# A change to a kernel

A Trainium2 kernel in raw Bass. Each change is traced through the code before it is run; then its result is given, and at the end why.

## The inputs

From the reference program:

~~~python
kernel_name = 'mk_adaln_attn_ffn_d2_seqx_r8_8de148'
~~~

The reference program's inputs, by name, type and shape:

~~~text
x: float32 [16, 128, 128]
cond_1024: float32 [16, 128]
L0_attn_key: float32 [256, 2, 128]
L0_attn_value: float32 [256, 2, 128]
L0_attn_in_proj_weight: float32 [384, 128]
L0_attn_out_weight: float32 [128, 128]
L0_cond2_weight_matrix: float32 [256, 128]
L0_cond2_W_proj: float32 [128, 128]
L0_cond2_b_proj: float32 [128]
L0_ffn_W_fc: float32 [512, 128]
L0_ffn_b_fc: float32 [512]
L0_ffn_A_fc: float32 [16, 128]
L0_ffn_B_fc: float32 [512, 16]
L0_ffn_W_proj: float32 [128, 512]
L0_ffn_b_proj: float32 [128]
L0_ffn_A_proj: float32 [16, 512]
L0_ffn_B_proj: float32 [128, 16]
L1_cond_Wx: float32 [128, 128]
L1_cond_Wh: float32 [128, 128]
L1_cond_b: float32 [128]
L1_attn_w_a: float32 [128, 128]
L1_attn_w_x: float32 [128, 128]
L1_attn_w_out: float32 [128, 64]
L1_attn_mat_v_real: float32 [64, 64]
L1_attn_mat_v_imag: float32 [64, 64]
L1_attn_last_hidden_real: float32 [64]
L1_attn_last_hidden_imag: float32 [64]
L1_cond2_Wxz: float32 [128, 128]
L1_cond2_bxz: float32 [128]
L1_cond2_Whz: float32 [128, 128]
L1_cond2_bhz: float32 [128]
L1_cond2_Wxr: float32 [128, 128]
L1_cond2_bxr: float32 [128]
L1_cond2_Whr: float32 [128, 128]
L1_cond2_bhr: float32 [128]
L1_cond2_Wxh: float32 [128, 128]
L1_cond2_bxh: float32 [128]
L1_cond2_Whh: float32 [128, 128]
L1_cond2_bhh: float32 [128]
L1_cond2_Whq: float32 [128, 128]
L1_cond2_bhq: float32 [128]
L1_ffn_Win: float32 [128, 64]
L1_ffn_bin_: float32 [64]
L1_ffn_W1: float32 [64, 16]
L1_ffn_b1: float32 [64, 16]
L1_ffn_W2: float32 [64, 16]
L1_ffn_b2: float32 [64]
L1_ffn_Wout: float32 [64, 128]
L1_ffn_bout: float32 [128]
~~~

## The kernel

This version passes the check below. Parts that the changes do not touch are left out, as marked.

~~~python
from contextlib import ExitStack
import numpy as np
import concourse.bass as bass
import concourse.mybir as mybir
F32 = mybir.dt.float32
F16 = mybir.dt.float16
BF16 = mybir.dt.bfloat16
I32 = mybir.dt.int32
ACT = mybir.ActivationFunctionType
ALU = mybir.AluOpType
AX = mybir.AxisListType
B, T, D = 16, 128, 128
TOK = B * T
NH, HD = 16, 8
F = 512
FB = F // 128
R = 16
NI = 64
NK = 8
CT = 8
CH = CT * B
NCH = T // CT
TILE = 512
NT = TOK // TILE
HB = B // 2
NEWTON_PER_CHUNK = 3
RSQRT_MAGIC = float(0x5f3759df)
RSQRT_STEPS = 3
QMAX = 127.0
ROUND = 12582912.0
def bc(ap, axis, n):
    v = ap.unsqueeze(axis)
    return v.to_broadcast(list(v.shape[:axis]) + [n] + list(v.shape[axis + 1:]))
def build(nc, d, out):
    with ExitStack() as ctx:
        def sb(name, shape, dt=F32):
            return ctx.enter_context(nc.sbuf_tensor(name, shape, dt))
        def sem(name):
            return ctx.enter_context(nc.semaphore(name))
        psum = ctx.enter_context(nc.psum_tensor("psum", [128, 8, 512], F32))
        bank = [psum[:, i, :] for i in range(8)]
        x_all = sb("x_all", [128, TOK])
        cond = sb("cond", [128, B])
        w_qkv = sb("w_qkv", [128, 3, 128])
        w_o = sb("w_o", [128, 128])
        ident = sb("ident", [128, 128])
        ones = sb("ones", [128, 128])
        kmask = sb("kmask", [128, 8])
        vmask = sb("vmask", [128, 8])
        rep_f = sb("rep_f", [128, CT, 128])
        rep = sb("rep", [128, CT, 128], BF16)
        c2_w = sb("c2_w", [128, 3, 128])
        c2_b = sb("c2_b", [128, 1])
        w_ff = sb("w_ff", [128, 2, F])
# ... lines 55 to 76 left out
        b_y = sb("b_y", [128, 1])
        prod = sb("prod", [128, NT, TILE])
        wts = sb("wts", [128, TOK])
        smax = sb("smax", [128, NT, TILE // B])
        ssum = sb("ssum", [128, NT, TILE // B])
        srec = sb("srec", [128, NT, TILE // B])
        qin = sb("qin", [128, 2, CH])
        q_par = sb("q_par", [128, 2, 2, CH])
# ... lines 85 to 90 left out
        pshift = sb("pshift", [128, NH, 16])
        probs = sb("probs", [128, NH, 16])
        psumr = sb("psumr", [128, NH])
        prec = sb("prec", [128, NH])
# ... lines 95 to 164 left out
        ld_w, ld_u, ld_att, ld_ff, ld_v, ld_rec, ld_l1 = (
            sem(n) for n in ("ld_w", "ld_u", "ld_att", "ld_ff", "ld_v", "ld_rec", "ld_l1"))
        ld_x = [sem("ld_x" + str(t)) for t in range(NT)]
        zeros_set, rep_set, q_setup, h0_set, s_div = (sem(n) for n in ("zeros_set", "rep_set", "q_setup", "h0_set", "s_div"))
        (c_prod, c_sum, c_max, c_sub, c_exp, c_tot, c_rec, c_wts) = (
# ... lines 170 to 172 left out
        (u_1, u_g, u_2, u_w, n_sq, n_fro, n_neg, n_sum, n_rec, n_x0) = (sem(n) for n in (
            "u_1", "u_g", "u_2", "u_w", "n_sq", "n_fro", "n_neg", "n_sum", "n_rec", "n_x0"))
        (s_qin, s_qkv, s_qpar, s_kbd, s_v1, s_v2, s_vs, s_vrep, s_vbd, s_sc, s_pmax, s_psub, s_exp, s_psum, s_prec,
         s_pt, s_ptb, s_pv, s_att, s_attt, s_attc, s_o, s_res) = (sem(n) for n in (
             "s_qin", "s_qkv", "s_qpar", "s_kbd", "s_v1", "s_v2", "s_vs", "s_vrep", "s_vbd", "s_sc", "s_pmax",
             "s_psub", "s_exp", "s_psum", "s_prec", "s_pt", "s_ptb", "s_pv", "s_att", "s_attt", "s_attc", "s_o",
             "s_res"))
        (n_t, n_d, n_x, n_ev) = (sem(n) for n in ("n_t", "n_d", "n_x", "n_ev"))
        (f_lg, f_lgc, f_fc, f_ge, f_pr, f_x) = (sem(n) for n in ("f_lg", "f_lgc", "f_fc", "f_ge", "f_pr", "f_x"))
        (split_w, split_b, split_c, r_mm, r_h16, r_h, r_low) = (
            sem(n) for n in ("split_w", "split_b", "split_c", "r_mm", "r_h16", "r_h", "r_low"))
# ... lines 184 to 194 left out
        def _(sp):
            sp.dma_start(w_ff[:, :, :], d["w_ff"]).then_inc(ld_w, 16)
            sp.dma_start(ident[:, :], d["ident"]).then_inc(ld_w, 16)
            for t in range(NT):
                at = slice(TILE * t, TILE * t + TILE)
                sp.dma_start(x_all[:, at], d["x"][:, at]).then_inc(ld_x[t], 16)
# ... lines 201 to 206 left out
            for dst, src in ((w_rnn[:, :], "w_rnn"), (w_ax[:, :, :], "w_ax"),
# ... lines 208 to 212 left out
                sp.dma_start(dst, d[src]).then_inc(ld_l1, 16)
            with sp.Fori(0, NCH // 2) as p:
                sp.wait_ge(q_x, p + 1)
                sp.dma_start(out[:, bass.ds(p * 2 * CH, 2 * CH)],
                             x_all[:, bass.ds(p * 2 * CH, 2 * CH)]).then_inc(stored, 16)
            sp.wait_ge(stored, 16 * (NCH // 2))
        W_LOADS, U_LOADS, ATT_LOADS, FF_LOADS, V_LOADS, L1_LOADS = 16 * 2, 16 * 3, 16 * 5, 16 * 3, 16 * 2, 16 * 17
        @block.gpsimd
        def _(pool):
# ... lines 222 to 224 left out
            pool.memset(vinv_r[:, :], 0.0).then_inc(zeros_set, 1)
            pool.memset(g_out[:, :, :, :], 0.0).then_inc(zeros_set, 1)
            pool.memset(vinv_i[:, :], 0.0).then_inc(zeros_set, 1)
            pool.memset(s_end[:, :, :], 0.0).then_inc(zeros_set, 1)
            pool.wait_ge(ld_att, ATT_LOADS)
            pool.tensor_copy(rep[:, :, :], rep_f[:, :, :]).then_inc(rep_set, 1)
            pool.wait_ge(ld_rec, 16)
            pool.tensor_copy(w_hi[:, :, :], w_rec[:, :, :]).then_inc(split_w, 1)
            pool.wait_ge(split_w, 1)
            pool.tensor_tensor(w_lo[:, :, :], w_rec[:, :, :], w_hi[:, :, :], ALU.subtract).then_inc(split_w, 1)
            pool.wait_ge(ld_w, W_LOADS)
            pool.wait_ge(ld_l1, L1_LOADS)
            pool.wait_ge(split_w, 2)
            for i, half in enumerate((slice(0, 64), slice(64, 128))):
                if i:
                    pool.wait_ge(w2_set, 1)
                pool.tensor_tensor(w2_d[half, :, :], bc(ident[half, half], 1, NK), bc(w2[half, :], 2, 64),
                                   ALU.mult).then_inc(w2_set, 1)
            pool.wait_ge(w2_set, 2)
            pool.memset(ones_b[:, :], 1.0).then_inc(split_b, 1)
            pool.tensor_copy(b_s[:, 0, :, :], b_in4[:, :, :]).then_inc(split_b, 1)
            pool.wait_ge(split_b, 2)
            pool.tensor_tensor(b_r1[:, :, :], b_in4[:, :, :], b_s[:, 0, :, :], ALU.subtract).then_inc(split_b, 1)
            pool.wait_ge(split_b, 3)
            pool.tensor_copy(b_s[:, 1, :, :], b_r1[:, :, :]).then_inc(split_b, 1)
            pool.wait_ge(split_b, 4)
            pool.tensor_tensor(b_s[:, 2, :, :], b_r1[:, :, :], b_s[:, 1, :, :], ALU.subtract).then_inc(split_b, 1)
        ZEROS = 7
        FFN_AT = ({0: (1,), 1: (2,), 2: (3, 4), 3: (5, 6), 4: (7,)}, {5: (0,)})
        RELU_AT = ({0: (5,), 1: (6,), 3: (7,)}, {4: (0,), 5: (1, 2), 6: (3, 4)})
        def gate(w, par):
            return bank[2 * par + w % 2][:, CH * (w // 2):CH * (w // 2) + CH]
        @block.tensor
        def _(pe):
            pe.wait_ge(zeros_set, 1)
            pe.wait_ge(ld_w, W_LOADS)
            pe.wait_ge(w_max, 1)
            pe.matmul(bank[6][0:2, 0:128], wmax[:, :], ident[:, :], start=True, stop=True).then_inc(w_row, 1)
            pe.wait_ge(w_diag, 1)
            pe.matmul(bank[6][:, 128:130], ones[0:2, :], wdiag[:, :], start=True, stop=True).then_inc(w_spread, 1)
            pe.wait_ge(ld_u, U_LOADS)
            pe.matmul(bank[5][:, 0:B], c2_w[:, 0, :], cond[:, :], start=True, stop=True).then_inc(u_1, 1)
            pe.wait_ge(u_g, 1)
            pe.matmul(bank[5][:, B:2 * B], c2_w[:, 1, :], u_c2[:, :], start=True, stop=True).then_inc(u_2, 1)
            pe.wait_ge(n_fro, 1)
            pe.matmul(bank[7][:, 0:1], ones[:, :], fro[:, 0:1], start=True, stop=True).then_inc(n_sum, 1)
            for t in range(NT):
                pe.wait_ge(c_prod, t + 1)
                pe.matmul(bank[t][:, :], ones[:, :], prod[:, t, :], start=True, stop=True).then_inc(c_sum, 1)
            def low_rank():
                pe.wait_ge(ld_ff, FF_LOADS)
                pe.wait_ge(c_sub, 2)
                pe.matmul(bank[0][:, :], a_ff[:, 0:128], b_ff[:, 0:F], start=True, stop=True)
                for k in range(FB):
                    mm = pe.matmul(bank[1][:, 128 * k:128 * k + 128], a_ff[:, 128 + 128 * k:256 + 128 * k],
                                   b_ff[:, F:F + 128], start=True, stop=True)
                mm.then_inc(w_lora, 1)
            def newton_t(n):
                if isinstance(n, int) and n == 0:
                    pe.wait_ge(n_x0, 1)
                else:
                    pe.wait_ge(n_ev, n)
                pe.matmul(bank[7][:, 0:128], a_t[:, :], xx[:, 0, :], start=True, stop=True).then_inc(n_t, 1)
            def newton_x(n):
                pe.wait_ge(n_d, n + 1)
                pe.matmul(bank[7][:, 128:256], xx[:, 1, :], dd[:, :], start=True, stop=True)
                pe.matmul(bank[7][:, 256:384], dd[:, :], xx[:, 1, :], start=True, stop=True).then_inc(n_x, 1)
            def qkv(c, par):
                pe.wait_ge(s_qin, c + 1)
                if isinstance(c, int) and c == 0:
                    pe.wait_ge(u_w, 1)
                elif isinstance(c, int) and c == 1:
                    pe.wait_ge(s_kbd, 1)
                else:
                    pe.wait_ge(s_kbd, c)
                    pe.wait_ge(s_ptb, 2 * c - 2)
                pe.matmul(bank[4][:, 0:128], w_qkv[:, 0, :], qin[:, par, :], start=True, stop=True)
                pe.matmul(bank[4][:, 128:256], w_qkv[:, 1, :], qin[:, par, :], start=True, stop=True)
                pe.matmul(bank[5][:, 256:384], qin[:, par, :], w_qkv[:, 2, :],
                          start=True, stop=True).then_inc(s_qkv, 1)
            def attention(c, par, front, back, ahead, ahead2):
                n, odd, b = NEWTON_PER_CHUNK * c, 1 - par, c - 1
                if front:
                    pe.wait_ge(s_qpar, 2 * c + 2)
                    pe.wait_ge(s_kbd, c + 1)
                    if back:
                        pe.wait_ge(s_psub, c)
                        newton_x(n - 1)
                    for g in range(4):
                        for h in range(2):
                            for o in range(2):
                                mm = pe.matmul(psum[32 * g:32 * g + 32, 2 + h, 0:128],
                                               q_par[64 * h:64 * h + 64, par, o, 32 * g:32 * g + 32],
                                               kbd[64 * h:64 * h + 64, par, 2 * g + o, :, :],
                                               start=(o == 0), stop=(o == 1))
                    mm.then_inc(s_sc, 1)
                if back:
                    pe.wait_ge(s_exp, c)
                    if front:
                        pe.wait_ge(s_vs, c + 1)
                    for h in range(2):
                        mm = pe.transpose(bank[5][:, 128 * h:128 * h + 128], probs[:, 8 * h:8 * h + 8, :], ident[:, :])
                    mm.then_inc(s_pt, 1)
                    if not front:
                        newton_x(n - 1)
                if front:
                    pe.wait_ge(s_vs, c + 1)
                    if back:
                        pe.wait_ge(s_vbd, 2 * c)
                    for pos in range(CT):
                        for part in range(3):
                            mm = pe.matmul(bank[pos // 4][:, 128 * (pos % 4):128 * (pos % 4) + 128],
                                           rep[:, pos, :], v_s[:, par, part, :],
                                           start=(part == 0), stop=(part == 2))
                    mm.then_inc(s_vrep, 1)
                    newton_t(n)
                if ahead:
                    qkv(c + 1, odd)
                if back:
                    pe.wait_ge(s_ptb, 2 * c)
                    pe.wait_ge(s_vbd, 2 * c)
                if front:
                    newton_x(n)
                if back:
                    for g in range(4):
                        for h in range(2):
                            for o in range(2):
                                mm = pe.matmul(bank[6][32 * g:32 * g + 32, 64 * h:64 * h + 64],
                                               pt_par[:, o, h, 32 * g:32 * g + 32],
                                               vbd[:, odd, 2 * (2 * g + o) + h, :, :],
                                               start=(o == 0), stop=(o == 1))
                    mm.then_inc(s_pv, 1)
                if front:
                    newton_t(n + 1)
                if back:
                    pe.wait_ge(s_att, c)
                    pe.transpose(bank[6][:, 128:256], attn[:, :, :], ident[:, :]).then_inc(s_attt, 1)
                if front:
                    newton_x(n + 1)
                if back:
                    pe.wait_ge(s_attc, c)
                    pe.matmul(bank[6][:, 256:384], w_o[:, :], attn_t[:, :], start=True, stop=True).then_inc(s_o, 1)
                if front:
                    newton_t(n + 2)
            pe.wait_ge(ld_att, ATT_LOADS)
            qkv(0, 0)
            low_rank()
            pe.wait_ge(zeros_set, ZEROS)
            pe.wait_ge(rep_set, 1)
            pe.wait_ge(c_sub, NT)
            pe.wait_ge(w_effs, 2)
            run_attention(pe, attention)
            pe.wait_ge(s_res, NCH)
            for t in range(NT):
                if t >= 2:
                    pe.wait_ge(f_lgc, t - 1)
                pe.matmul(bank[t % 2][:, :], c2_w[:, 2, :], x_all[:, TILE * t:TILE * t + TILE],
                          start=True, stop=True).then_inc(f_lg, 1)
                pe.wait_ge(f_lgc, t + 1)
                for k in range(FB):
                    if t >= 1:
                        pe.wait_ge(f_ge, FB * (t - 1) + k + 1)
                    pe.matmul(bank[2 + k][:, :], w_eff[:, 0, 128 * k:128 * k + 128], logits[:, t % 2, :],
                              start=True, stop=True).then_inc(f_fc, 1)
                if t >= 1:
                    pe.wait_ge(f_x, t)
                for k in range(FB):
                    pe.wait_ge(f_ge, FB * t + k + 1)
                    mm = pe.matmul(bank[6][:, :], w_eff[:, 1, 128 * k:128 * k + 128], g_ff[:, t % 2, k, :],
                                   start=(k == 0), stop=(k == FB - 1))
                mm.then_inc(f_pr, 1)
            pe.wait_ge(ld_l1, L1_LOADS)
            pe.wait_ge(f_x, NT)
            for k in range(2):
                mm = pe.matmul(bank[7][:, 128 * k:128 * k + 128], v_ri[:, k, :], w_out2[0:64, :],
                               start=True, stop=True)
            mm.then_inc(o_mm, 1)
            pe.wait_ge(split_w, 2)
            pe.wait_ge(split_b, 5)
            pe.wait_ge(w2_set, 2)
            pe.wait_ge(split_c, 2)
            pe.wait_ge(v_out, 6)
            def bias(ps, w, first):
                for part in range(3):
                    pe.matmul(ps, b_s[:, part, w, :], ones_b[:, :], start=(first and part == 0), stop=False,
                              skip_group_check=True)
            def rnn_in(k, par):
                ps = bank[5][:, CH * par:CH * par + CH]
                bias(ps, 3, True)
                pe.matmul(ps, w_rnn[:, :], x_all[:, bass.ds(k * CH, CH)], start=False, stop=False,
                          skip_group_check=True)
            def gate_x(w, par, c):
                pe.matmul(gate(w, par), w_gx[:, w, :], x_all[:, bass.ds(c * CH, CH)], start=False,
                          stop=False, skip_group_check=True)
            def four(ps, w, hi, lo, hi_ready, lo_ready, done):
                hi_ready()
                pe.matmul(ps, w_lo[:, w, :], hi, start=False, stop=False, skip_group_check=True)
                pe.matmul(ps, w_hi[:, w, :], hi, start=False, stop=False, skip_group_check=True)
                lo_ready()
                pe.matmul(ps, w_lo[:, w, :], lo, start=False, stop=False, skip_group_check=True)
                pe.matmul(ps, w_hi[:, w, :], lo, start=False, stop=True, skip_group_check=True).then_inc(done, 1)
            def nothing():
                pass
            def scan_ax(par, parts):
                for i in parts:
                    h, w = i // 4, i % 4
                    mm = pe.matmul(bank[4][64 * h:64 * h + 64, NI * w:NI * w + NI], w_ax[:, w, :],
                                   h_rnn[:, par, :, HB * h:HB * h + HB], start=True, stop=True)
                    if i == 7:
                        mm.then_inc(a_mm, 1)
            def scan_y(par, parts):
                for i in parts:
                    h, w = i // 3, i % 3
                    ps = bank[6][:, 0:CH].rearrange("p (t b) -> p t b", b=B)[:, :, HB * h:HB * h + HB]
                    rhs = s_all[:, w, :] if w < 2 else xc[:, par, 1, 1:CT + 1, :]
                    mm = pe.matmul(ps, g_out[:, h, w, :], rhs, start=(i == 0), stop=(i == 5),
                                   skip_group_check=True)
                    if i == 5:
                        mm.then_inc(y_mm, 1)
            def ffn_g(pair, kks):
                for kk in kks:
                    pe.wait_ge(q_re, NK * pair + kk + 1)
                    mm = pe.matmul(bank[7][0:64, 0:2 * CH], w2_d[:, kk, :], relu[:, kk, :],
                                   start=(kk == 0), stop=(kk == NK - 1))
                    if kk == NK - 1:
                        mm.then_inc(g_mm, 1)
            def tick(k, par, rnn, front, scan, gru, y_, ffn, pair):
                c1, c2, c3, c4 = k - 1, k - 2, k - 3, k - 4
                odd = 1 - par
                for j in range(CT):
# ... lines 455 to 470 left out
                    if front and j == 0:
                        pe.wait_ge(r_h, CT * c1 + CT)
                        if not (isinstance(c1, int) and c1 == 0):
                            pe.wait_ge(u_cp, c1)
                        scan_ax(odd, (0, 1))
# ... lines 476 to 522 left out
                    if front and j == 7:
                        pe.wait_ge(a_xn, c1 + 1)
                        pe.matmul(bank[4][:, 256:384], vinv_i[:, :], xc[:, odd, 0:2, 0:CT, :],
                                  start=False, stop=True).then_inc(u_mm, 1)
                    if j == 7 and rnn is True and not (isinstance(k, int) and k == NCH - 1):
                        pe.wait_ge(r_h16, CT * k + CT)
                        rnn_in(k + 1, odd)
# ... lines 530 to 533 left out
        def _(act):
# ... lines 535 to 542 left out
            act.activation(u_c2[:, :], bank[5][:, 0:B], ACT.Gelu, bias=c2_b[:, 0:1]).then_inc(u_g, 1)
            for t in range(NT):
                act.wait_ge(c_sub, t + 1)
                act.activation(wts[:, TILE * t:TILE * t + TILE], prod[:, t, :], ACT.Exp,
                               scale=float(D) ** -0.5).then_inc(c_exp, 1)
            def newton_ev(n):
                act.wait_ge(n_x, n + 1)
                act.activation(xx[:, :, :], bank[7][:, 128:384], ACT.Copy).then_inc(n_ev, 1)
            def qkv_parts(c, par):
                act.wait_ge(s_qkv, c + 1)
                for o in range(2):
                    src = bank[4][:, 0:CH].rearrange("p (g o s) -> p g o s", g=4, o=2)[:, :, o, :]
                    dst = q_par[:, par, o, :].rearrange("p (g o s) -> p g o s", g=4, o=2)[:, :, o, :]
                    act.activation(dst, src, ACT.Copy).then_inc(s_qpar, 1)
            def k_heads(c, par, heads):
                for h in heads:
                    op = act.activation(kbd[:, par, :, h, :], bank[4][:, 128:256].rearrange("p (o s) -> p o s", o=CT),
                                        ACT.Copy, scale=kmask[:, h:h + 1])
                    if h == 7:
                        op.then_inc(s_kbd, 1)
            def attention(c, par, front, back, ahead, ahead2):
                n, odd = NEWTON_PER_CHUNK * c, 1 - par
                if back:
                    act.wait_ge(s_pt, c)
                    for o in range(2):
                        src = bank[5][:, 0:256].rearrange("p (h g o s) -> p h g o s", h=2, g=4, o=2)[:, :, :, o, :]
                        dst = pt_par[:, o, :, :].rearrange("p h (g o s) -> p h g o s", g=4, o=2)[:, :, :, o, :]
                        act.activation(dst, src, ACT.Copy).then_inc(s_ptb, 1)
                    newton_ev(n - 1)
                if front:
                    act.wait_ge(s_psub, c + 1)
                    if back:
                        act.wait_ge(s_psum, c)
                    act.activation(probs[:, :, :], pshift[:, :, :], ACT.Exp, scale=HD ** -0.5).then_inc(s_exp, 1)
                if ahead:
                    qkv_parts(c + 1, odd)
                if front:
                    newton_ev(n)
                if ahead:
                    k_heads(c + 1, odd, range(5))
                if back:
                    act.wait_ge(s_attt, c)
                    act.activation(attn_t[:, :], bank[6][:, 128:256], ACT.Copy).then_inc(s_attc, 1)
                if front:
                    newton_ev(n + 1)
                if ahead:
                    k_heads(c + 1, odd, range(5, 8))
            act.wait_ge(zeros_set, ZEROS)
            act.wait_ge(ld_att, ATT_LOADS)
            qkv_parts(0, 0)
            k_heads(0, 0, range(8))
            run_attention(act, attention)
            for t in range(NT):
                for k in range(FB):
                    act.wait_ge(f_fc, FB * t + k + 1)
                    if t >= 2 and k == 0:
                        act.wait_ge(f_pr, t - 1)
                    act.activation(g_ff[:, t % 2, k, :], bank[2 + k][:, :], ACT.Gelu,
                                   bias=bias_ff[:, k:k + 1]).then_inc(f_ge, 1)
            act.wait_ge(ld_l1, L1_LOADS)
            act.wait_ge(h0_set, 2)
            def square_step(c1, i):
                act.wait_ge(a_y, (RSQRT_STEPS + 1) * c1 + i + 1)
                act.activation(rsq_t[:, :, :], rsq[:, :, :], ACT.Square).then_inc(a_yy, 1)
            def tick(k, par, rnn, front, scan, gru, y_, ffn, pair):
                c1, c2, c3, c4 = k - 1, k - 2, k - 3, k - 4
                odd = 1 - par
                for j in range(CT):
                    cols = slice(B * j, B * j + B)
                    if gru:
                        n = CT * c3 + j
                        act.wait_ge(g_rmm, n + 1)
                        act.activation(g_r[:, :], gate(0, odd)[:, cols], ACT.Sigmoid).then_inc(g_rs, 1)
                        act.wait_ge(g_zmm, n + 1)
                        act.activation(g_z[:, :], gate(1, odd)[:, cols], ACT.Sigmoid).then_inc(g_zs, 1)
                        act.activation(g_omz[:, :], gate(1, odd)[:, cols], ACT.Sigmoid,
                                       scale=-1.0).then_inc(g_oz, 1)
                    if rnn:
                        m = CT * k + j
                        act.wait_ge(r_mm, m + 1)
                        ps = bank[5][:, CH * par + B * j:CH * par + B * j + B]
                        act.activation(h_rnn[:, par, j, :], ps, ACT.Tanh).then_inc(r_h, 1)
                        act.activation(r_hi[:, :], ps, ACT.Tanh).then_inc(r_h16, 1)
                    if ffn and par == 0 and j == 5:
                        act.wait_ge(g_mm, pair + 1)
                        act.activation(g_s[:, :], bank[7][0:64, 0:2 * CH], ACT.Identity,
                                       bias=b2[:, 0:1]).then_inc(g_cp, 1)
                    if front and j in (4, 5, 6):
# ... lines 631 to 669 left out
        def _(dve):
# ... lines 671 to 675 left out
            dve.wait_ge(w_top, 1)
            dve.tensor_scalar(wdiag[:, :], ident[0:2, 0:2], wtop[:, 0:1], None, ALU.mult).then_inc(w_diag, 1)
            dve.wait_ge(w_spread, 1)
            top = bank[6][:, 128:130]
# ... lines 680 to 706 left out
            def by_b(ap):
                return ap.rearrange("p (t b) -> p t b", b=B)
            def cond_prod(t):
                dve.wait_ge(ld_x[t], 16)
                dve.tensor_tensor(by_b(prod[:, t, :]), by_b(x_all[:, TILE * t:TILE * t + TILE]),
                                  bc(cond[:, :], 1, TILE // B), ALU.mult).then_inc(c_prod, 1)
            def cond_shift(t):
                dve.wait_ge(c_sum, t + 1)
                dve.tensor_reduce(smax[:, t, :], by_b(bank[t][:, :]), AX.X, ALU.max).then_inc(c_max, 1)
                dve.wait_ge(c_max, t + 1)
                dve.tensor_tensor(by_b(prod[:, t, :]), by_b(bank[t][:, :]), bc(smax[:, t, :], 2, B),
                                  ALU.subtract).then_inc(c_sub, 1)
            def cond_norm(t):
                dve.wait_ge(c_exp, t + 1)
                wt = by_b(wts[:, TILE * t:TILE * t + TILE])
                dve.tensor_reduce(ssum[:, t, :], wt, AX.X, ALU.add).then_inc(c_tot, 1)
                dve.wait_ge(c_tot, t + 1)
                dve.reciprocal(srec[:, t, :], ssum[:, t, :]).then_inc(c_rec, 1)
                dve.wait_ge(c_rec, t + 1)
                dve.tensor_tensor(wt, wt, bc(srec[:, t, :], 2, B), ALU.mult).then_inc(c_wts, 1)
            def newton_d(n):
                dve.wait_ge(n_t, n + 1)
                dve.scalar_tensor_tensor(dd[:, :], bank[7][:, 0:128], -1.0, two_i[:, :],
                                         ALU.mult, ALU.add).then_inc(n_d, 1)
            def q_in(c, par):
                dve.tensor_tensor(qin[:, par, :], x_all[:, bass.ds(c * CH, CH)], wts[:, bass.ds(c * CH, CH)],
                                  ALU.mult).then_inc(s_qin, 1)
            def v_part(c, par, step):
                v = bank[5][:, 256:384]
                if step == 0:
                    dve.wait_ge(s_qkv, c + 1)
                    dve.tensor_copy(v_s[:, par, 0, :], v).then_inc(s_v1, 1)
                if step == 1:
                    dve.wait_ge(s_v1, 2 * c + 1)
                    dve.tensor_tensor(v_r1[:, :], v, v_s[:, par, 0, :], ALU.subtract).then_inc(s_v1, 1)
                if step == 2:
                    dve.wait_ge(s_v1, 2 * c + 2)
                    dve.tensor_copy(v_s[:, par, 1, :], v_r1[:, :]).then_inc(s_v2, 1)
                if step == 3:
                    dve.wait_ge(s_v2, c + 1)
                    dve.tensor_tensor(v_s[:, par, 2, :], v_r1[:, :], v_s[:, par, 1, :], ALU.subtract).then_inc(s_vs, 1)
            def attn_out(b):
                dve.wait_ge(s_prec, b + 1)
                dve.wait_ge(s_pv, b + 1)
                dve.tensor_tensor(attn[:, :, :], bank[6][:, 0:128].rearrange("p (h e) -> p h e", h=NH),
                                  bc(prec[:, :], 2, HD), ALU.mult).then_inc(s_att, 1)
            def v_heads(c, par, k):
                dve.tensor_tensor(vbd[:, par, 8 * k:8 * k + 8, :, :],
                                  bank[k][:, :].rearrange("p (o h e) -> p o h e", o=8, h=8),
                                  bc(bc(vmask[:, :], 1, 8), 3, 8), ALU.mult).then_inc(s_vbd, 1)
            def attention(c, par, front, back, ahead, ahead2):
                n, odd = NEWTON_PER_CHUNK * c, 1 - par
                if back:
                    dve.wait_ge(s_exp, c)
                    dve.tensor_reduce(psumr[:, :], probs[:, :, :], AX.X, ALU.add).then_inc(s_psum, 1)
                if front:
                    dve.wait_ge(s_sc, c + 1)
                    sc = psum[:, 2:4, 0:128].rearrange("p k (h t) -> p k h t", h=8)
                    dve.tensor_reduce(pmax[:, :].rearrange("p (k h) -> p k h", k=2), sc, AX.X, ALU.max).then_inc(s_pmax, 1)
                if back:
                    dve.wait_ge(s_psum, c)
                    dve.reciprocal(prec[:, :], psumr[:, :]).then_inc(s_prec, 1)
                if front:
                    dve.wait_ge(s_pmax, c + 1)
                    dve.tensor_tensor(pshift[:, :, :].rearrange("p (k h) t -> p k h t", k=2), sc,
                                      bc(pmax[:, :].rearrange("p (k h) -> p k h", k=2), 3, 16),
                                      ALU.subtract).then_inc(s_psub, 1)
                    newton_d(n)
                    dve.wait_ge(s_vrep, c + 1)
                    v_heads(c, par, 0)
                if ahead:
                    v_part(c + 1, odd, 0)
                if back:
                    attn_out(c - 1)
                if ahead:
                    v_part(c + 1, odd, 1)
                if front:
                    v_heads(c, par, 1)
                    newton_d(n + 1)
                if ahead:
                    v_part(c + 1, odd, 2)
                if ahead2:
                    q_in(c + 2, par)
                if ahead:
                    v_part(c + 1, odd, 3)
                if back:
                    dve.wait_ge(s_o, c)
                    xc_ = x_all[:, bass.ds((c - 1) * CH, CH)]
                    dve.tensor_tensor(xc_, bank[6][:, 256:384], xc_, ALU.add).then_inc(s_res, 1)
                if front:
                    newton_d(n + 2)
            dve.wait_ge(ld_u, U_LOADS)
            cond_prod(0)
            dve.wait_ge(u_2, 1)
            dve.tensor_copy(u_pr[:, :], bank[5][:, B:2 * B]).then_inc(u_w, 1)
            dve.wait_ge(n_sum, 1)
            dve.reciprocal(fro[:, 1:2], bank[7][:, 0:1]).then_inc(n_rec, 1)
            cond_prod(1)
            cond_shift(0)
            cond_prod(2)
            cond_shift(1)
            dve.wait_ge(n_rec, 1)
            dve.wait_ge(n_neg, 2)
            dve.tensor_scalar(xx[:, 0, :], a_t[:, :], fro[:, 1:2], 2.0, ALU.mult, ALU.mult)
            dve.tensor_scalar(xx[:, 1, :], a_n[:, :], fro[:, 1:2], 2.0, ALU.mult, ALU.mult).then_inc(n_x0, 1)
            cond_norm(0)
            dve.wait_ge(c_wts, 1)
            q_in(0, 0)
            cond_prod(3)
            q_in(1, 1)
            cond_shift(2)
            cond_norm(1)
            cond_shift(3)
            cond_norm(2)
            cond_norm(3)
            dve.wait_ge(ld_att, ATT_LOADS)
            dve.wait_ge(zeros_set, ZEROS)
            for step in range(4):
                v_part(0, 0, step)
            dve.wait_ge(w_err, 2)
            dve.tensor_tensor(wq[:, :, :], w_ff[:, :, :], wq2[:, :, :], ALU.add).then_inc(q_setup, 1)
            dve.tensor_scalar(two_i[:, :], ident[:, :], 2.0, None, ALU.mult).then_inc(q_setup, 1)
            dve.tensor_copy(c_hi[:, :], cond[:, :]).then_inc(split_c, 1)
            dve.wait_ge(split_c, 1)
            dve.tensor_tensor(c_lo[:, :], cond[:, :], c_hi[:, :], ALU.subtract).then_inc(split_c, 1)
            dve.wait_ge(q_setup, 4)
            dve.wait_ge(w_lora, 1)
            for k in range(2):
                dve.scalar_tensor_tensor(w_eff[:, k, :], bank[k][:, :], 2.0, wq[:, k, :],
                                         ALU.mult, ALU.add).then_inc(w_effs, 1)
            dve.wait_ge(c_wts, NT)
            run_attention(dve, attention)
            for t in range(NT):
                dve.wait_ge(f_lg, t + 1)
                if t >= 2:
                    dve.wait_ge(f_fc, FB * (t - 1))
                dve.tensor_tensor(by_b(logits[:, t % 2, :]), by_b(bank[t % 2][:, :]), bc(u_pr[:, :], 1, TILE // B),
                                  ALU.add).then_inc(f_lgc, 1)
                dve.wait_ge(f_pr, t + 1)
                xt = x_all[:, TILE * t:TILE * t + TILE]
                dve.scalar_tensor_tensor(xt, bank[6][:, :], bias_ff[:, FB:FB + 1], xt,
                                         ALU.add, ALU.add).then_inc(f_x, 1)
            dve.wait_ge(zeros_set, ZEROS)
            dve.wait_ge(n_ev, NEWTON_PER_CHUNK * NCH)
            dve.tensor_copy(vinv_r[0:64, 0:64], xx[0:64, 1, 0:64]).then_inc(v_inv, 1)
            dve.tensor_copy(vinv_r[64:128, 64:128], xx[64:128, 1, 64:128]).then_inc(v_inv, 1)
            dve.tensor_copy(vinv_i[0:64, 0:64], xx[0:64, 1, 64:128]).then_inc(v_inv, 1)
            dve.tensor_scalar(vinv_i[64:128, 64:128], xx[64:128, 1, 0:64], -1.0, None, ALU.mult).then_inc(v_inv, 1)
            dve.wait_ge(ld_l1, L1_LOADS)
            dve.tensor_copy(h0_3[:, 1:3], h0_ri[:, :]).then_inc(h0_set, 1)
            dve.tensor_scalar(h0_3[:, 0:1], h0_ri[:, 1:2], -1.0, None, ALU.mult).then_inc(h0_set, 1)
            dve.wait_ge(o_mm, 1)
            for h in range(2):
                rows = slice(64 * h, 64 * h + 64)
                dve.tensor_copy(g_out[rows, h, 0, :], bank[7][rows, 0:128]).then_inc(v_out, 1)
                dve.tensor_scalar(g_out[rows, h, 1, :], bank[7][rows, 128:256], -1.0, None, ALU.mult).then_inc(v_out, 1)
                dve.tensor_copy(g_out[rows, h, 2, :], w_out2[rows, :]).then_inc(v_out, 1)
            def magnitude(c1):
                dve.wait_ge(a_sq, c1 + 1)
                dve.tensor_tensor(mag[:, :, :], ax2[:, :, 0, :], ax2[:, :, 1, :], ALU.add).then_inc(a_mag, 1)
            def rsqrt_guess(c1):
                dve.wait_ge(a_mag, c1 + 1)
                dve.tensor_scalar(rsq[:, :, :].bitcast(I32), mag[:, :, :].bitcast(I32), -0.5, RSQRT_MAGIC,
                                  ALU.mult, ALU.add).then_inc(a_y, 1)
            def rsqrt_u(c1, i):
                dve.wait_ge(a_yy, RSQRT_STEPS * c1 + i + 1)
                dve.scalar_tensor_tensor(rsq_u[:, :, :], rsq_t[:, :, :], -0.5, mag[:, :, :],
                                         ALU.mult, ALU.mult).then_inc(a_myy, 1)
            def rsqrt_y(c1, i):
                dve.wait_ge(a_myy, RSQRT_STEPS * c1 + i + 1)
                dve.scalar_tensor_tensor(rsq[:, :, :], rsq_u[:, :, :], 1.5, rsq[:, :, :],
                                         ALU.add, ALU.mult).then_inc(a_y, 1)
            def scan_inputs(c1, par):
                dve.wait_ge(a_y, (RSQRT_STEPS + 1) * (c1 + 1))
                dve.tensor_tensor(root[:, :, :], mag[:, :, :], rsq[:, :, :], ALU.mult).then_inc(a_root, 1)
                dve.wait_ge(a_root, c1 + 1)
                dve.wait_ge(a_cp, c1 + 1)
                dve.tensor_tensor(xc[:, par, 1:3, 1:CT + 1, :].rearrange("p c t b -> p c (t b)"), ax[:, 1, :, :],
                                  bc(root[:, 1, :], 1, 2), ALU.mult).then_inc(a_xc, 1)
            def a_inverse(c1):
                dve.tensor_scalar(den_a[:, :], mag[:, 0, :], 1.0, None, ALU.add).then_inc(a_den, 1)
                dve.wait_ge(a_den, c1 + 1)
                dve.reciprocal(inv_a[:, :], den_a[:, :]).then_inc(a_inv, 1)
            def gate_factor(c1):
                dve.wait_ge(a_inv, c1 + 1)
                dve.tensor_tensor(fac_a[:, :], root[:, 0, :], inv_a[:, :], ALU.mult).then_inc(a_fac, 1)
            def a_quads(c1):
                dve.wait_ge(a_fac, c1 + 1)
                dve.tensor_tensor(a4[:, :, 0:4:3], bc(ax[:, 0, 0, :], 2, 2), bc(fac_a[:, :], 2, 2), ALU.mult)
                dve.tensor_tensor(a4[:, :, 2], ax[:, 0, 1, :], fac_a[:, :], ALU.mult)
                dve.scalar_tensor_tensor(a4[:, :, 1], ax[:, 0, 1, :], -1.0, fac_a[:, :],
                                         ALU.mult, ALU.mult).then_inc(a_a4, 1)
            def scan_start(c2):
                dve.wait_ge(u_cp, c2 + 1)
                dve.tensor_tensor(s_w[:, :, :], s_end[:, :, :], u_first[:, :, :], ALU.add).then_inc(s_init, 1)
                dve.wait_ge(s_init, c2 + 1)
                dve.wait_ge(a_a4, c2 + 1)
            def scan_mul(c2, i):
                if i >= 1:
                    dve.wait_ge(s_red, CT * c2 + i)
                at = slice(HB * i, HB * i + HB)
                dve.tensor_tensor(m3[:, at, :, 0:2], a4[:, at, :].rearrange("p b (c k) -> p b c k", c=2),
                                  bc(s_w[:, :, :], 2, 2), ALU.mult).then_inc(s_m, 1)
            def scan_sum(c2, i):
                dve.wait_ge(s_m, CT * c2 + i + 1)
                at = slice(HB * i, HB * i + HB)
                if i < CT - 1:
                    dve.tensor_reduce(s_w[:, :, :], m3[:, at, :, :], AX.X, ALU.add).then_inc(s_red, 1)
                else:
                    dve.tensor_reduce(s_end[:, :, :], m3[:, at, :, 0:2], AX.X, ALU.add).then_inc(s_red, 1)
                    dve.tensor_tensor(s_all[:, :, :].rearrange("p c n -> p n c"), m3[:, :, :, 0], m3[:, :, :, 1],
                                      ALU.add).then_inc(s_s, 1)
            def tick(k, par, rnn, front, scan, gru, y_, ffn, pair):
                c1, c2, c3, c4 = k - 1, k - 2, k - 3, k - 4
                odd = 1 - par
                for j in range(CT):
                    if gru:
# ... lines 924 to 926 left out
                        dve.wait_ge(g_rs, n + 1)
                        if not start:
                            dve.wait_ge(g_h, n)
                        dve.tensor_tensor(rh_hi[:, :], g_r[:, :], before, ALU.mult).then_inc(g_rh16, 1)
# ... lines 931 to 984 left out
def run_attention(eng, attention):
    def one(c):
        attention(c, c % 2, c < NCH, c >= 1, c + 1 < NCH, c + 2 < NCH)
    one(0)
    with eng.Fori(0, NCH // 2 - 2) as i:
        attention(2 * i + 1, 1, True, True, True, True)
        attention(2 * i + 2, 0, True, True, True, True)
    for c in range(NCH - 3, NCH + 1):
        one(c)
def run_ticks(eng, tick):
    def one(k):
        tick(k, k % 2, k < NCH, 1 <= k <= NCH, 2 <= k <= NCH + 1, 3 <= k <= NCH + 2, 4 <= k <= NCH + 3,
             5 <= k <= NCH + 4, (k - 5) // 2)
    for k in range(5):
        one(k)
    with eng.Fori(0, NCH // 2 - 3) as i:
        tick(2 * i + 5, 1, True, True, True, True, True, True, i)
        tick(2 * i + 6, 0, True, True, True, True, True, True, i)
    for k in range(NCH - 1, NCH + 5):
        one(k)
def kernel(**inputs):
# ... lines 1006 to 1016 left out
    arrays = {
# ... lines 1018 to 1020 left out
        "w_o": a["L0_attn_out_weight"].T,
        "ident": np.eye(128, dtype=f32),
        "kmask": (p[:, None] % 64 // HD == np.arange(8)).astype(f32),
        "vmask": (p[:, None] // 16 == np.arange(8)).astype(f32),
# ... lines 1025 to 1055 left out
    d = {k: nc.dram_tensor("in_" + k, v.shape, mybir.dt.from_np(v.dtype), kind="ExternalInput").ap()
         for k, v in arrays.items()}
    out = nc.dram_tensor("out_t", (D, TOK), F32, kind="ExternalOutput").ap()
# ... lines 1059 to 1062 left out
~~~

## The check

Each version is built for the chip and then run in the instruction-level simulator with its race detector on. The run must end, and the outputs must be finite and agree with the reference within bounds. A version can fail by a data race, a semaphore race, a deadlock, NaN or inf, wrong values, a read of memory that it has not written, or a refusal by the build. The simulator fills memory that was never written with NaN and refuses most reads of bytes that still belong to an earlier tile.

## Change 1, to the kernel above

~~~diff
--- before.py
+++ after.py
@@ -23,7 +23,8 @@
 TILE = 512
 NT = TOK // TILE
 HB = B // 2
-NEWTON_PER_CHUNK = 3
+NEWTON_PER_CHUNK = 2
+NEWTON_PER_TILE = 4
 RSQRT_MAGIC = float(0x5f3759df)
 RSQRT_STEPS = 3
 QMAX = 127.0
@@ -250,6 +251,7 @@
             pool.wait_ge(split_b, 4)
             pool.tensor_tensor(b_s[:, 2, :, :], b_r1[:, :, :], b_s[:, 1, :, :], ALU.subtract).then_inc(split_b, 1)
         ZEROS = 7
+        NEWTONS = NEWTON_PER_CHUNK * NCH + NEWTON_PER_TILE * NT
         FFN_AT = ({0: (1,), 1: (2,), 2: (3, 4), 3: (5, 6), 4: (7,)}, {5: (0,)})
         RELU_AT = ({0: (5,), 1: (6,), 3: (7,)}, {4: (0,), 5: (1, 2), 6: (3, 4)})
         def gate(w, par):
@@ -309,7 +311,13 @@
                     pe.wait_ge(s_kbd, c + 1)
                     if back:
                         pe.wait_ge(s_psub, c)
-                        newton_x(n - 1)
+                        pe.wait_ge(s_vs, c + 1)
+                if back:
+                    pe.wait_ge(s_exp, c)
+                    for h in range(2):
+                        mm = pe.transpose(bank[5][:, 128 * h:128 * h + 128], probs[:, 8 * h:8 * h + 8, :], ident[:, :])
+                    mm.then_inc(s_pt, 1)
+                if front:
                     for g in range(4):
                         for h in range(2):
                             for o in range(2):
@@ -319,14 +327,7 @@
                                                start=(o == 0), stop=(o == 1))
                     mm.then_inc(s_sc, 1)
                 if back:
-                    pe.wait_ge(s_exp, c)
-                    if front:
-                        pe.wait_ge(s_vs, c + 1)
-                    for h in range(2):
-                        mm = pe.transpose(bank[5][:, 128 * h:128 * h + 128], probs[:, 8 * h:8 * h + 8, :], ident[:, :])
-                    mm.then_inc(s_pt, 1)
-                    if not front:
-                        newton_x(n - 1)
+                    newton_x(n - 1)
                 if front:
                     pe.wait_ge(s_vs, c + 1)
                     if back:
@@ -354,18 +355,14 @@
                                                vbd[:, odd, 2 * (2 * g + o) + h, :, :],
                                                start=(o == 0), stop=(o == 1))
                     mm.then_inc(s_pv, 1)
-                if front:
-                    newton_t(n + 1)
                 if back:
                     pe.wait_ge(s_att, c)
                     pe.transpose(bank[6][:, 128:256], attn[:, :, :], ident[:, :]).then_inc(s_attt, 1)
                 if front:
-                    newton_x(n + 1)
+                    newton_t(n + 1)
                 if back:
                     pe.wait_ge(s_attc, c)
                     pe.matmul(bank[6][:, 256:384], w_o[:, :], attn_t[:, :], start=True, stop=True).then_inc(s_o, 1)
-                if front:
-                    newton_t(n + 2)
             pe.wait_ge(ld_att, ATT_LOADS)
             qkv(0, 0)
             low_rank()
@@ -381,20 +378,33 @@
                 pe.matmul(bank[t % 2][:, :], c2_w[:, 2, :], x_all[:, TILE * t:TILE * t + TILE],
                           start=True, stop=True).then_inc(f_lg, 1)
                 pe.wait_ge(f_lgc, t + 1)
+                n = NEWTON_PER_CHUNK * NCH + NEWTON_PER_TILE * t
+                newton_t(n)
                 for k in range(FB):
                     if t >= 1:
                         pe.wait_ge(f_ge, FB * (t - 1) + k + 1)
                     pe.matmul(bank[2 + k][:, :], w_eff[:, 0, 128 * k:128 * k + 128], logits[:, t % 2, :],
                               start=True, stop=True).then_inc(f_fc, 1)
+                    if k == 0:
+                        newton_x(n)
+                    if k == 1:
+                        newton_t(n + 1)
+                    if k == 2:
+                        newton_x(n + 1)
+                newton_t(n + 2)
                 if t >= 1:
                     pe.wait_ge(f_x, t)
                 for k in range(FB):
                     pe.wait_ge(f_ge, FB * t + k + 1)
                     mm = pe.matmul(bank[6][:, :], w_eff[:, 1, 128 * k:128 * k + 128], g_ff[:, t % 2, k, :],
                                    start=(k == 0), stop=(k == FB - 1))
+                    if k == 1:
+                        newton_x(n + 2)
+                        newton_t(n + 3)
                 mm.then_inc(f_pr, 1)
+                newton_x(n + 3)
             pe.wait_ge(ld_l1, L1_LOADS)
-            pe.wait_ge(f_x, NT)
+            pe.wait_ge(n_ev, NEWTONS)
             for k in range(2):
                 mm = pe.matmul(bank[7][:, 128 * k:128 * k + 128], v_ri[:, k, :], w_out2[0:64, :],
                                start=True, stop=True)
@@ -583,8 +593,6 @@
                 if back:
                     act.wait_ge(s_attt, c)
                     act.activation(attn_t[:, :], bank[6][:, 128:256], ACT.Copy).then_inc(s_attc, 1)
-                if front:
-                    newton_ev(n + 1)
                 if ahead:
                     k_heads(c + 1, odd, range(5, 8))
             act.wait_ge(zeros_set, ZEROS)
@@ -599,6 +607,10 @@
                         act.wait_ge(f_pr, t - 1)
                     act.activation(g_ff[:, t % 2, k, :], bank[2 + k][:, :], ACT.Gelu,
                                    bias=bias_ff[:, k:k + 1]).then_inc(f_ge, 1)
+                    n = NEWTON_PER_CHUNK * NCH + NEWTON_PER_TILE * t
+                    if k != 1:
+                        newton_ev(n + (0, 0, 1, 2)[k])
+                newton_ev(n + 3)
             act.wait_ge(ld_l1, L1_LOADS)
             act.wait_ge(h0_set, 2)
             def square_step(c1, i):
@@ -759,6 +771,8 @@
                 if back:
                     dve.wait_ge(s_exp, c)
                     dve.tensor_reduce(psumr[:, :], probs[:, :, :], AX.X, ALU.add).then_inc(s_psum, 1)
+                if ahead2:
+                    q_in(c + 2, par)
                 if front:
                     dve.wait_ge(s_sc, c + 1)
                     sc = psum[:, 2:4, 0:128].rearrange("p k (h t) -> p k h t", h=8)
@@ -780,21 +794,16 @@
                     attn_out(c - 1)
                 if ahead:
                     v_part(c + 1, odd, 1)
+                    v_part(c + 1, odd, 2)
+                    v_part(c + 1, odd, 3)
                 if front:
                     v_heads(c, par, 1)
-                    newton_d(n + 1)
-                if ahead:
-                    v_part(c + 1, odd, 2)
-                if ahead2:
-                    q_in(c + 2, par)
-                if ahead:
-                    v_part(c + 1, odd, 3)
                 if back:
                     dve.wait_ge(s_o, c)
                     xc_ = x_all[:, bass.ds((c - 1) * CH, CH)]
                     dve.tensor_tensor(xc_, bank[6][:, 256:384], xc_, ALU.add).then_inc(s_res, 1)
                 if front:
-                    newton_d(n + 2)
+                    newton_d(n + 1)
             dve.wait_ge(ld_u, U_LOADS)
             cond_prod(0)
             dve.wait_ge(u_2, 1)
@@ -842,12 +851,14 @@
                     dve.wait_ge(f_fc, FB * (t - 1))
                 dve.tensor_tensor(by_b(logits[:, t % 2, :]), by_b(bank[t % 2][:, :]), bc(u_pr[:, :], 1, TILE // B),
                                   ALU.add).then_inc(f_lgc, 1)
+                for i in range(NEWTON_PER_TILE):
+                    newton_d(NEWTON_PER_CHUNK * NCH + NEWTON_PER_TILE * t + i)
                 dve.wait_ge(f_pr, t + 1)
                 xt = x_all[:, TILE * t:TILE * t + TILE]
                 dve.scalar_tensor_tensor(xt, bank[6][:, :], bias_ff[:, FB:FB + 1], xt,
                                          ALU.add, ALU.add).then_inc(f_x, 1)
             dve.wait_ge(zeros_set, ZEROS)
-            dve.wait_ge(n_ev, NEWTON_PER_CHUNK * NCH)
+            dve.wait_ge(n_ev, NEWTONS)
             dve.tensor_copy(vinv_r[0:64, 0:64], xx[0:64, 1, 0:64]).then_inc(v_inv, 1)
             dve.tensor_copy(vinv_r[64:128, 64:128], xx[64:128, 1, 64:128]).then_inc(v_inv, 1)
             dve.tensor_copy(vinv_i[0:64, 0:64], xx[0:64, 1, 64:128]).then_inc(v_inv, 1)
~~~

### Trace

1. Hunks in order.
- Constants: `NEWTON_PER_CHUNK` 3→2, new `NEWTON_PER_TILE = 4`, new `NEWTONS`.
- PE attention: the probs transposes (bank 5, `s_pt`) move ahead of the scores (banks 2, 3), with the `s_vs` wait. `newton_x(n - 1)` (bank 7) follows the scores. `newton_t(n + 1)` moves after the attn transpose; the in-chunk `newton_x(n + 1)` and `newton_t(n + 2)` go.
- PE FFN: four Newton steps per tile. The tail wait changes from `f_x, NT` to `n_ev, NEWTONS`.
- ACT: `newton_ev(n + 1)` leaves attention; four evacuations join each FFN tile.
- DVE: `q_in(c + 2)` moves up, v steps 2 and 3 come before `v_heads(c, par, 1)`, and `newton_d(n + 1)` goes last. Four `newton_d` per FFN tile; the final wait uses `NEWTONS`.

2. Counts. NCH = 16, NT = 4. Old total 3·16 = 48; new total 2·16 + 4·4 = 48. Each step increments `n_t`, `n_d`, `n_x`, `n_ev` once. `NEWTONS` = 48 is the final `n_ev` value, so convergence is unchanged.

3. Is the Newton order on PE still t, x, t, x? Chunk 0: t(0), x(0), t(1). Chunk 1 (n=2): x(1), t(2), x(2), t(3). Chunk 15 (n=30): x(29), t(30), x(30), t(31). Chunk 16, back only: x(31). Tile 0 has n=32: t32, x32, t33, x33, t34, x34, t35, x35. Tile 3 has n=44 and ends at x47. No index is skipped or repeated.

4. Does bank 7 stay safe? `newton_t(n)` waits `n_ev` ≥ n, so ACT has finished reading columns 128:384. `newton_x(n)` waits `n_d` ≥ n+1, so DVE has finished columns 0:128. `newton_d` waits `n_t`, hence runs after the previous evacuation. No two engines hold the bank at once. `dd` is rewritten only after `n_t` n+1, which PE issues behind x(n-1); the Trainium skill on the tensor engine states that matmuls complete in program order. `xx` is rewritten only after `n_x`.

5. Deadlock in attention, c=0. PE waits `s_qpar` 2 and `s_kbd` 1 and runs the scores; vrep waits `s_vs` 1; t(0) waits `n_x0`. qkv(1) needs `s_qin` 2, satisfied by the two initial `q_in`. x(0) needs `n_d` 1 and t(1) needs `n_ev` 1; ACT supplies the latter after exp and `qkv_parts(1)`. DVE ends on `newton_d(1)` with `n_t` 2. It closes.

6. Middle trip, c=5, n=10. PE waits `s_psub` 5, `s_vs` 6 and `s_exp` 5, all produced in chunk 4 before anything that needs chunk 5. x(9) waits `n_d` 10: DVE's chunk 4 ends with `newton_d(9)`, after `s_o` 4 and `n_t` 10, both from PE's chunk 4. ACT's first waits, `s_pt` 5 then `n_x` 10, match PE order. t(10) waits `n_ev` 10; qkv(6) waits `s_qin` 7, `s_kbd` 6, `s_ptb` 10. x(10) waits `n_d` 11, from DVE before its `s_vrep` wait. attn_out needs `s_pv` 5. PE's t(11) waits `n_ev` 11, which ACT reaches without `s_attt`; then `s_attc` 5 follows from `s_attt` 5. No cycle.

7. Bank 5 after the move: can a transpose write while DVE reads V in columns 256:384? For front chunks `pe.wait_ge(s_vs, c + 1)` comes before the transposes, so V steps 0 and 1 are done. Chunk 16 has no such wait, but its last V was chunk 15, whose `s_vs` 16 PE took in chunk 15. ACT's reads of 0:256 finish before qkv(c+1) by `s_ptb`, and DVE's next V read follows that qkv. Closed.

8. `probs` and `pt_par`. Exp(c) overwrites `probs` after `s_pt` c and `s_psum` c, so both readers are finished. `pt_par` is rewritten after `s_pt` c, which PE signals behind the previous chunk's PV.

9. Bank 6 between chunks: PV(c) writes columns 0:128 while the residual of chunk c-1 may still read 256:384? PE's x(n-1) waits `n_d` 2c, and that increment belongs to `newton_d(2c-1)`, now placed behind the residual add. The VectorE queue is strict FIFO by the skill's PSUM page. Chunk 16 has the same x(31) before PV. The moved `newton_d` keeps the guard.

10. `q_in(c+2)` moved up overwrites `qin[:, par]`, last read by qkv(c). DVE took `s_qkv` c+1 in `v_part(c)` step 0 one chunk earlier (in the setup when c=0), and that increment sits on the last qkv matmul. The chunk c+2 columns of `x_all` are untouched by the residual of c-1. Inside the Fori c runs 1..12, so c+2 ≤ 14.

11. V steps grouped: step 1 waits `s_v1` 2c+3, step 2 waits 2c+4, step 3 waits `s_v2` c+2 (for chunk c+1). Neighbouring dependent operations have their waits. `v_s[odd]` was last read by vrep(c-1), covered by `s_vrep` c. `vbd[par]` at c was last read by PV in chunk c-1, covered by that chunk's `s_pv`.

12. FFN tile 0. t32 needs `n_ev` 32 from ACT's chunk 16. FC0; x32 needs `n_d` 33 from DVE right after `f_lgc`. FC1; t33 needs `n_ev` 33, which ACT gives after gelu 0. FC2; x33. FC3; t34 needs `n_ev` 34, given after gelu 2. Projection 0 and 1 need `f_ge` 2; x34; t35 needs `n_ev` 35, given after gelu 3. Projection 2, 3, `f_pr`, x35; ACT's `newton_ev(35)` closes. DVE's four `newton_d` come before `f_pr`, and PE needs no `f_x` of this tile before t35.

13. Later tiles. t=2: ACT waits `f_pr` 1, long past; PE's `f_x` 2 comes from DVE tile 1. DVE waits `f_fc` 4. t=3 is the same, ending with `n_ev` 48. `mm` for `f_pr` is still projection 3, since the helpers assign nothing outside. The open group is in bank 6 and the Newton products go to bank 7, so no `first_mm` disturbs it.

14. Removed `f_x, NT`: who now protects bank 6 and the last `x_all` tile? The next PE writes are the output products in bank 7, guarded by `n_ev` 48. Before `rnn_in` or `scan_y`, PE executes `pe.wait_ge(v_out, 6)`; those DVE increments lie behind the last `f_x` in its FIFO. Closed. `vinv` waits `n_ev` 48 as well.

15. New operands: only existing buffers and engines; no space grows. `tick` and `kernel` are partly unprinted, but the change does not touch them.

16. Nothing failing was found. The riskiest change is dropping the `f_x, NT` wait, closed by `pe.wait_ge(v_out, 6)`; next is the early bank 5 transpose, closed by `pe.wait_ge(s_vs, c + 1)`. The version is expected to pass.

Verdict before the run: it passes the check (chance of passing: 90 in 100).

### Result

The version passed the check.

## Why change 1 passed

A near version failed with a data race:

~~~text
PsumBankConflict: PSUM bank conflict (core 0): PE WRITE(psum) and the earlier DVE READ(psum) both use PSUM bank 6, partitions 0-31, and nothing orders them: the earlier instruction is DVE instruction #288 and engine PE is only synchronized with DVE instructions through #287.
Prior Instruction I-4380 : DVE TensorTensor wait:S[s_o]>=15 out=[dt.float32@x_all_set+1792:[[2048, 128], [1, 128]]] in=[dt.float32@psum_set+3328:[[4096, 128], [1, 128]], dt.float32@x_all_set+1792:[[2048, 128], [1, 128]]] op=AluOpType.add  update:S[s_res]++1
[cut]
~~~

From that version to this one:

~~~diff
--- before.py
+++ after.py
@@ -799,9 +799,10 @@
                 if front:
                     v_heads(c, par, 1)
-                    newton_d(n + 1)
                 if back:
                     dve.wait_ge(s_o, c)
                     xc_ = x_all[:, bass.ds((c - 1) * CH, CH)]
                     dve.tensor_tensor(xc_, bank[6][:, 256:384], xc_, ALU.add).then_inc(s_res, 1)
+                if front:
+                    newton_d(n + 1)
             dve.wait_ge(ld_u, U_LOADS)
             cond_prod(0)
~~~

The fragile place is bank 6 at the end of attention. In chunk 16 PE writes columns 0:128 with the PV matmuls, while DVE in chunk 15 reads columns 256:384 for the residual of columns `+1792`, that is chunk 14. Different columns do not help: the PSUM page of the Trainium skill states that two engines in one bank and quadrant collide.

PE's only late link to DVE there is `newton_x(n - 1)`. With n = 32 it runs `pe.wait_ge(n_d, n + 1)` for step 31, so `n_d` ≥ 32. DVE's chunk 15 raises that value in `newton_d(n + 1)`, which now stands after the residual add. The other PV waits, `s_ptb` and `s_vbd` at 32, do not cover the add.

The near version issued `newton_d(31)` first. Its message says PE knew DVE only through #287, while the residual waiting `s_o` ≥ 15 was #288. So #287 is likely `newton_d(31)`, and the unnamed PE write likely the first PV group, partitions 0-31.

Middle chunks have a second guard: `newton_x(n)` before PV waits for the chunk's first `newton_d`, which follows the earlier residual. Chunk 16 has no front part, so it lacks this.

On a chip. No chip run of this version is shown, and a pass in the simulator leaves that open.

The trace in hindsight. Step 9 decided it: "now placed behind the residual add", and "Chunk 16 has the same x(31) before PV". Recounted, x(31) waits `n_d` 32, which `newton_d(31)` raises in chunk 15 after the residual; the near version's message confirms that this placement matters. Step 9 does not mention that middle chunks are also held by `newton_x(n)`. The pass settles, for the simulator, the doubts over early bank 5 transposes, the Newton steps in the FFN and the dropped `f_x, NT` wait. Step 15 relied on left-out parts of `tick` and `kernel` only in noting that the diff does not touch them.

To carry over. When a semaphore meant for one data chain also orders another buffer, and its increment is moved or steps are removed, check that the increment still follows the other buffer's last access, above all in the final loop trip, where conditional waits drop out.
